# A change to a kernel

A Trainium2 kernel in raw Bass. Each change is traced through the code before it is run; then its result is given, and at the end why.

## The inputs

From the reference program:

~~~python
kernel_name = 'mk_decoder_preln_d1_seqx_r4_4a2bb2'
~~~

The reference program's inputs, by name, type and shape:

~~~text
x: float32 [16, 256, 256]
ctx_1024: float32 [16, 77, 256]
L0_attn_w_cq: float32 [256, 96]
L0_attn_g_qnorm: float32 [96]
L0_attn_w_dq_nope: float32 [96, 512]
L0_attn_w_dq_rope: float32 [96, 1024]
L0_attn_w_ckv: float32 [256, 32]
L0_attn_g_kvnorm: float32 [32]
L0_attn_w_dk_nope: float32 [32, 512]
L0_attn_w_dv: float32 [32, 512]
L0_attn_w_krope: float32 [256, 64]
L0_attn_w_imp: float32 [256, 1]
L0_attn_w_selk: float32 [256, 1536]
L0_attn_w_selv: float32 [256, 512]
L0_attn_w_wink: float32 [256, 1536]
L0_attn_w_winv: float32 [256, 512]
L0_attn_w_gate: float32 [256, 3]
L0_attn_w_proj: float32 [512, 256]
L0_xattn_Wq: float32 [256, 256]
L0_xattn_bq: float32 [256]
L0_xattn_Wk: float32 [256, 256]
L0_xattn_bk: float32 [256]
L0_xattn_Wv: float32 [256, 256]
L0_xattn_bv: float32 [256]
L0_xattn_Wo: float32 [256, 256]
L0_xattn_bo: float32 [256]
L0_ffn_w_gate: float32 [768, 256]
L0_ffn_w_up: float32 [768, 256]
L0_ffn_w_down: float32 [256, 768]
~~~

## The kernel

This version passes the check below. Parts that the changes do not touch are left out, as marked.

~~~python
from contextlib import ExitStack
import numpy as np
import concourse.bass as bass
from concourse import mybir
ALU = mybir.AluOpType
ACT = mybir.ActivationFunctionType
AX = mybir.AxisListType
F32 = mybir.dt.float32
BF16 = mybir.dt.bfloat16
P = 128
B, T, C = 16, 256, 256
TT, CT = T // P, C // P
HEADS, GROUP = 16, 4
GROUPS = HEADS // GROUP
PART = 32
# ... lines 16 to 18 left out
KEEP = 64
QL, KVL = 96, 32
LC = QL + KVL + 3
CTX = 77
XD = C // HEADS
XH = P // XD
INNER = 768
IT = INNER // P
# ... lines 27 to 43 left out
    def __init__(self, sem, per, first=0):
        self.sem, self.per, self.first = sem, per, first
    def wait(self, eng, b, k):
        assert k + self.first > 0
        eng.wait_ge(self.sem, b * self.per + k + self.first)
    def wait_all(self, eng, passes):
        eng.wait_ge(self.sem, passes * self.per + self.first)
def build(nc, io):
    with ExitStack() as outer:
        x1_dram = nc.dram_tensor("x1_scratch", (B, P, TT * C), F32, kind="Internal").ap()
        h_dram = nc.dram_tensor("h_scratch", (B, P, CT * T), F32, kind="Internal").ap()
        x2_dram = nc.dram_tensor("x2_scratch", (B, P, TT * C), F32, kind="Internal").ap()
# ... lines 56 to 61 left out
def self_attention(nc, io, x1_dram, ident, hmax):
    with ExitStack() as ctx:
# ... lines 64 to 67 left out
        def prime(eng, *signals):
            for s in signals:
                eng.sem_inc(s.sem, s.first)
# ... lines 71 to 80 left out
        w_proj = sb("w_proj", [P, GROUPS, C])
# ... lines 82 to 86 left out
        before = sb("before", [P, TT, T])
# ... lines 88 to 91 left out
        xin = sb("xin", [P, TT, C])
        xres = sb("x_residual", [P, TT, C])
# ... lines 94 to 97 left out
        xn = sb("xn", [P, TT, C])
# ... lines 99 to 131 left out
        x1 = sb("x1", [P, TT, C])
        ps = ctx.enter_context(nc.psum_tensor("ps", [P, 8, 512], F32))
# ... lines 134 to 152 left out
        s_xnT_ps = signal("xnT_ps", 1)
# ... lines 154 to 196 left out
        ahead = {
            4: ([], ["stats"]),
            6: ([], ["norm"]),
# ... lines 200 to 255 left out
        def _(sp):
            prime(sp, *s_group, s_out)
# ... lines 258 to 294 left out
        def _(pe):
            prime(pe, s_selT_ps)
            pe.wait_ge(s_w.sem, 16 * len(loads))
            pe.wait_ge(s_init.sem, 5)
            def normed_transposes(b):
# ... lines 300 to 303 left out
                m.then_inc(s_xnT_ps.sem, 1)
# ... lines 305 to 448 left out
            def projection(b):
                s_o.wait(pe, b, GROUPS)
                for i in range(TT):
                    for g in range(GROUPS):
                        m = pe.matmul(bO[:, i * C:(i + 1) * C], OT[:, g, i * P:(i + 1) * P], w_proj[:, g, :],
# ... lines 454 to 472 left out
        def _(act):
# ... lines 474 to 487 left out
            def take(todo):
                for b, step in todo:
                    if step == "xnT":
                        s_xnT_ps.wait(act, b, 1)
# ... lines 492 to 505 left out
                    elif step in ("value0", "value1", "value2", "value3", "value4"):
                        k = int(step[5:])
                        s_v_ps.wait(act, b, k + 1)
                        rows = KEEP if k == 4 else P
                        copy(V[0:rows, k, :], bM[0:rows, :], s_v)
# ... lines 511 to 546 left out
        def _(pool):
            prime(pool, s_rot)
# ... lines 549 to 555 left out
            def inverse_root(b, k, out, src, n, ready, done):
                ready.wait(pool, b, k)
                pool.tensor_tensor(out, src, minus_half[:, 0:n], ALU.pow).then_inc(done.sem, 1)
            def rotate(b, k, out, width):
                s_mul.wait(pool, b, k + 1)
                pool.tensor_tensor(out, rot1[:, :, 0:width], rot2[:, :, 0:width], ALU.add)\
                    .then_inc(s_rot.sem, 1)
            def take(todo):
                for b, step in todo:
                    if step == "stats":
                        inverse_root(b, 1, rstd[:, :], vareps[:, :], TT, s_ve, s_rstd)
                    elif step == "ms":
                        inverse_root(b, 4, rlat[:, :, :].rearrange("p a b -> p (a b)"),
# ... lines 569 to 580 left out
            def scale(b, h):
                s_coef.wait(pool, b, h + 1)
                pool.tensor_tensor(held[:, 1 + h % 2:2 + h % 2], minus_half[:, 0:1], minus_half[:, 1:2], ALU.add)
# ... lines 584 to 601 left out
        def _(dve):
            prime(dve, s_x1, s_xn)
# ... lines 604 to 607 left out
            def statistics(b):
# ... lines 609 to 616 left out
                dve.tensor_scalar(vareps[:, :], meanvar[:, :, 1], LN_EPS, None, ALU.add).then_inc(s_ve.sem, 1)
            def norm(b):
# ... lines 619 to 623 left out
            def mean_squares(b):
                s_lat.wait(dve, b, 1)
                s_rot.wait(dve, b, 0)
                for k, (i, n, a, z) in enumerate(latent_parts):
                    if k:
                        s_ms.wait(dve, b, k)
                    dve.tensor_tensor_reduce(sq[:, 0, 0:z - a], lat[:, i, a:z], lat[:, i, a:z],
                                             1.0 / (z - a), RMS_EPS, ALU.mult, ALU.add,
# ... lines 632 to 637 left out
            def own_importance(b):
                s_srow.wait(dve, b, 1)
                for i in range(TT):
                    dve.tensor_tensor_reduce(junk[:, i, 0:P], srow[:, i * P:(i + 1) * P], ident[:, :], 1.0,
                                             0.0, ALU.mult, ALU.add, scol[:, i:i + 1]).then_inc(s_rankop.sem, 1)
            def ties(b):
# ... lines 644 to 647 left out
                for i in range(TT):
                    s_rankop.wait(dve, b, 3 + i)
                    dve.tensor_tensor_reduce(junk[:, i, :], junk[:, i, :], before[:, i, :], 1.0, 0.0,
                                             ALU.mult, ALU.add, tie[:, i:i + 1]).then_inc(s_rankop.sem, 1)
            def larger(b):
# ... lines 653 to 656 left out
                for i in range(TT):
                    s_rankop.wait(dve, b, 7 + i)
                    dve.tensor_reduce(cnt[:, i:i + 1], junk[:, i, :], AX.X, ALU.add)\
                        .then_inc(s_rankop.sem, 1)
                for i in range(TT):
                    s_rankop.wait(dve, b, 9 + i)
                    dve.tensor_scalar(chosen[:, i:i + 1], cnt[:, i:i + 1], tie[:, i:i + 1], KEEP - 0.5,
                                      ALU.add, ALU.is_lt).then_inc(s_chosen.sem, 1)
# ... lines 665 to 690 left out
            takes = {"stats": statistics, "norm": norm, "ms": mean_squares, "nlat": normed_latents,
# ... lines 692 to 708 left out
                            .then_inc(s_gate.sem, 1)
                    elif step == "krope":
                        s_kr_ps.wait(dve, b, 1)
                        products(b, 0, halves, rope_k, T, scale=1.0 / HEADS)
                    elif isinstance(step, tuple) and step[1] != 1:
                        group_products(b, *step)
            def maxima(b, h):
                S = head_scores(h)
                s_s.wait(dve, b, h + 1)
                if h >= 2:
                    s_exp.wait(dve, b, 6 * (h - 1))
                m = nmax[:, h % 2, :]
                both = lambda at, n, apart: S[:, at:at + 2 * apart].rearrange("p (a k) -> p a k", k=apart)[:, :, 0:n]
                dve.tensor_reduce(m[:, 0:2], both(S1, T, T + KEEP), AX.X, ALU.max, negate=True)\
                    .then_inc(s_max.sem, 1)
                dve.tensor_reduce(m[:, 3:5], both(S0, P, P + KEEP), AX.X, ALU.max, negate=True)\
                    .then_inc(s_max.sem, 1)
                sel = S[:, S1 + T:S0 + P + KEEP].rearrange("p (a k) -> p a k", k=KEEP)
                dve.tensor_reduce(m[:, 2:6:3], sel[:, 0:8:7, :], AX.X, ALU.max, negate=True)\
                    .then_inc(s_max.sem, 1)
            def coefficients(b, h):
                s_exp.wait(dve, b, 6 * (h + 1))
                if h >= 2:
                    s_pn.wait(dve, b, 6 * (h - 1))
                if h == 0:
                    s_gate.wait(dve, b, 2)
                dve.reciprocal(rinv[:, h % 2, :], rsum[:, h % 2, :]).then_inc(s_rinv.sem, 1)
                s_rinv.wait(dve, b, h + 1)
                dve.tensor_tensor(coef[:, h % 2, :].rearrange("p (a k) -> p a k", a=2),
                                  rinv[:, h % 2, :].rearrange("p (a k) -> p a k", a=2),
                                  gate[:, :].unsqueeze(1).to_broadcast([P, 2, 3]), ALU.mult)\
                    .then_inc(s_coef.sem, 1)
            def evacuate(b, h):
                s_pt_ps.wait(dve, b, h + 1)
                dve.tensor_copy(PT[:, h % GROUP, 0:2 * T], b4).then_inc(s_pta.sem, 1)
            def row(b, nxt):
                for h in range(SLOTS):
                    take(steps(b, h, 0, nxt))
                    if h < HEADS:
                        maxima(b, h)
                    take(steps(b, h, 1, nxt))
                    if 1 <= h <= HEADS:
                        coefficients(b, h - 1)
                    if LAG <= h < HEADS + LAG:
                        evacuate(b, h - LAG)
                s_proj.wait(dve, b, 1)
                s_xres.wait(dve, b, 16)
                s_out.wait(dve, b, 0)
                dve.tensor_tensor(x1[:, :, :].rearrange("p a b -> p (a b)"), bO,
                                  xres[:, :, :].rearrange("p a b -> p (a b)"), ALU.add).then_inc(s_x1.sem, 1)
            take([(0, s) for s in first_row])
            with dve.Fori(0, B - 1) as b:
                row(b, True)
            row(B - 1, False)
def cross_attention(nc, io, x1_dram, h_dram, x2_dram, ident, hmax):
    with ExitStack() as ctx:
        def sb(name, shape, dt=F32):
            return ctx.enter_context(nc.sbuf_tensor(name, shape, dt))
        def two(name, shape):
            return [sb(name + "_%d" % r, shape) for r in range(2)]
        def signals(name, per=1, first=0):
            return [Signal(ctx.enter_context(nc.semaphore("s_%s_%d" % (name, r))), per, first)
                    for r in range(2)]
        def prime(eng, *pairs):
            for pair in pairs:
                for s in pair:
                    eng.sem_inc(s.sem, s.first)
        w_x = sb("w_x", [P, 4, CT, C])
        own16 = sb("own16", [P, XH])
        xb = sb("xb", [P, 2, CT])
        xrow = sb("xrow", [P, 2, C])
        minus_half = sb("minus_half2", [P, TT])
        x1 = two("x1", [P, TT, C])
        x1b = two("x1b", [P, TT, C])
        ctxT = two("ctxT", [P, CT, CTX])
        stats = two("stats2", [P, 2, TT, 6])
        meanvar = two("meanvar2", [P, 2, TT, 2])
        vareps = two("vareps2", [P, 2, TT])
        rstd = two("rstd2", [P, 2, TT])
        held = two("held2", [P, 1])
# ... lines 789 to 794 stand in the diff
        nmax2 = two("nmax2", [P, HEADS])
        P2 = two("P2", [P, TT, HEADS, CTX])
        rs2 = two("rs2", [P, TT, HEADS])
        ri2 = two("ri2", [P, TT, HEADS])
        PT2 = two("PT2", [P, HEADS, T])
        O2T = two("O2T", [P, CT, T])
        x2 = two("x2", [P, TT, C])
        hT = two("hT", [P, CT, T])
        hm = two("hm", [P, 1])
        ps = ctx.enter_context(nc.psum_tensor("ps_x", [P, 8, 512], F32))
        bank = lambda r, n: ps[:, 4 * r + n, :]
        loads = [(w_x, "w_x"), (own16, "own16"), (xb, "xb"), (xrow, "xrow")]
        s_w = ctx.enter_context(nc.semaphore("s_x_weights"))
        s_init = ctx.enter_context(nc.semaphore("s_x_init"))
        s_in = signals("x1_loaded", 32)
        s_ln = [signals("x_ln_ops_1", 5), signals("x_ln_ops_2", 5)]
# ... lines 811 to 831 stand in the diff
        s_hm = signals("h_max", 1)
        s_hmax = Signal(ctx.enter_context(nc.semaphore("s_h_running_max")), 2, first=1)
        s_out = signals("x_stored", 32, first=1)
        PAIRS = B // 2
        STAGES = 10
        def rows(eng, early, first, second):
            def period(old, new, nxt):
                for k in range(STAGES):
                    for row, stages in ((old, second), (new, first), (nxt, early)):
                        if row:
                            for step in stages.get(k, []):
                                step(*row)
            period(None, None, (0, 0))
            period(None, (0, 0), (0, 1))
            with eng.Fori(0, PAIRS - 1) as b:
                period((b, 0), (b, 1), (b + 1, 0))
                period((b, 1), (b + 1, 0), (b + 1, 1))
            period((PAIRS - 1, 0), (PAIRS - 1, 1), None)
            period((PAIRS - 1, 1), None, None)
        def tile(step, i):
            return lambda b, r: step(b, r, i)
        block = ctx.enter_context(nc.Block())
        @block.sync
        def _(sp):
            prime(sp, s_out)
            for tile, name in loads:
                dims = len(tile.shape)
                dst = tile[:, :] if dims == 2 else tile[:, :, :] if dims == 3 else tile[:, :, :, :]
                sp.dma_start(dst, io[name]).then_inc(s_w, 16)
            def load(b, r):
                s_x1b[r].wait(sp, b, 0)
                sp.dma_start(x1[r][:, :, :].rearrange("p a b -> p (a b)"),
                             x1_dram[bass.ds(2 * b + r, 1)].rearrange("o p c -> p (o c)"))\
                    .then_inc(s_in[r].sem, 16)
                s_kv_ps[r].wait(sp, b, 0)
                sp.dma_start(ctxT[r][:, :, :], io["ctxT"][bass.ds(2 * b + r, 1)].rearrange(
                    "o (i p) c -> p (o i) c", p=P)).then_inc(s_in[r].sem, 16)
            def store(b, r):
                s_x2[r].wait(sp, b, 1)
                sp.dma_start(x2_dram[bass.ds(2 * b + r, 1)].rearrange("o p c -> p (o c)"),
                             x2[r][:, :, :].rearrange("p a b -> p (a b)")).then_inc(s_out[r].sem, 16)
                s_xnT[1][r].wait(sp, b, 1)
                sp.dma_start(h_dram[bass.ds(2 * b + r, 1)].rearrange("o p c -> p (o c)"),
                             hT[r][:, :, :].rearrange("p a b -> p (a b)")).then_inc(s_out[r].sem, 16)
            for r in range(2):
                load(0, r)
            with sp.Fori(0, PAIRS - 1) as b:
                for r in range(2):
                    load(b + 1, r)
                    store(b, r)
            for r in range(2):
                store(PAIRS - 1, r)
            for r in range(2):
# ... lines 885 to 904 stand in the diff
                    s_o2[r].wait(pe, b, 0)
                for i in range(TT):
                    for c in range(CT):
                        m = pe.transpose(bank(r, 2)[:, c * T + i * P:c * T + (i + 1) * P],
                                         xn[r][:, k, i, c * P:(c + 1) * P], ident[:, :])
                m.then_inc(s_xnT_ps[k][r].sem, 1)
            def queries(b, r):
                s_xnT[0][r].wait(pe, b, 1)
                s_x2[r].wait(pe, b, 0)
                for f in range(CT):
                    for c in range(CT):
                        m = pe.matmul(bank(r, 3)[:, f * T:(f + 1) * T], w_x[:, 0, c, f * P:(f + 1) * P],
                                      xnT[r][:, c, :], start=(c == 0), stop=(c == CT - 1))
                m.then_inc(s_q2_ps[r].sem, 1)
            def scores(b, r, i):
                if i:
                    s_sub2[r].wait(pe, b, 2 * i)
# ... lines 922 to 928 stand in the diff
                        m = pe.matmul(bank(r, 2 * f + n)[:, 0:4 * CTX], q2[r][:, f, i * P:(i + 1) * P],
                                      Kbd[r][:, f, 4 * n:4 * n + 4, :].rearrange("p a b -> p (a b)"),
                                      start=True, stop=True)
                m.then_inc(s_s2[r].sem, 1)
            def probs_transposes(b, r, i):
                s_n2[r].wait(pe, b, i + 1)
                s_sub2[r].wait(pe, b, 4)
                for n in range(4):
                    k = 4 * i + n
                    if k >= 2:
                        s_t2[r].wait(pe, b, k - 1)
                    for m4 in range(4):
                        m = pe.transpose(bank(r, n % 2)[0:CTX, m4 * P:(m4 + 1) * P],
                                         P2[r][:, i, 4 * n + m4, :], ident[:, :])
# ... lines 943 to 948 stand in the diff
                        m = pe.matmul(bank(r, 2)[32 * j:32 * (j + 1), f * T:(f + 1) * T],
                                      Vz[r][:, pair, w, :, :].rearrange("p a b -> p (a b)"),
                                      PT2[r][0:CTX, 2 * pair + w, :], start=(w == 0 and f == 0), stop=(w == 1),
                                      skip_group_check=True)
                m.then_inc(s_o2_ps[r].sem, 1)
            def output(b, r):
                s_o2[r].wait(pe, b, 1)
                for i in range(TT):
                    for f in range(CT):
# ... lines 958 to 964 stand in the diff
        @block.scalar
        def _(act):
            prime(act, s_t2, s_o2, s_xnT[1])
            def copy(out, src, sig):
                act.activation(out, src, ACT.Copy).then_inc(sig.sem, 1)
            def normed(b, r, k):
                s_xnT_ps[k][r].wait(act, b, 1)
                if k:
                    s_out[r].wait(act, b, 0)
                copy((hT if k else xnT)[r][:, :, :].rearrange("p a b -> p (a b)"), bank(r, 2), s_xnT[k][r])
            def exps(b, r, i):
                s_sub2[r].wait(act, b, 2 * i + 2)
                p = P2[r][:, i, :, :].rearrange("p h k -> p (h k)")
                act.activation(p, p, ACT.Exp).then_inc(s_e2[r].sem, 1)
            def evacuate(b, r, i):
                for n in range(4):
                    s_t2_ps[r].wait(act, b, 4 * i + n + 1)
                    copy(PT2[r][0:CTX, 4 * n:4 * n + 4, i * P:(i + 1) * P],
                         bank(r, n % 2)[0:CTX, :].rearrange("p (h t) -> p h t", h=4), s_t2[r])
            def heads_out(b, r):
                s_o2_ps[r].wait(act, b, 1)
                copy(O2T[r][:, :, :].rearrange("p a b -> p (a b)"), bank(r, 2), s_o2[r])
            rows(act, {7: [tile(normed, 0)]},
                 {3: [tile(exps, 0)], 5: [tile(exps, 1)]},
                 {3: [tile(evacuate, 0)], 5: [tile(evacuate, 1)], 6: [heads_out], 9: [tile(normed, 1)]})
        @block.gpsimd
        def _(pool):
            prime(pool, s_x1b)
            for r in range(2):
                pool.memset(Vz[r][:, :, :, :, :], 0.0).then_inc(s_init, 1)
            pool.memset(minus_half[:, :], -0.5).then_inc(s_init, 1)
            pool.wait_ge(s_w, 16 * len(loads))
            pool.wait_ge(s_init, 3)
            def inverse_root(b, r, k):
                s_ln[k][r].wait(pool, b, 5)
                pool.tensor_tensor(rstd[r][:, k, :], vareps[r][:, k, :], minus_half[:, :], ALU.pow)\
                    .then_inc(s_rstd[k][r].sem, 1)
            def biased(b, r):
                s_in[r].wait(pool, b, 32)
                s_x2[r].wait(pool, b, 0)
                s_xn[0][r].wait(pool, b, 2)
                pool.tensor_tensor(x1b[r][:, :, :], x1[r][:, :, :],
                                   xrow[:, 1:2, :].to_broadcast([P, TT, C]), ALU.add)\
                    .then_inc(s_x1b[r].sem, 1)
            def blocks(b, r):
                s_kv[r].wait(pool, b, 1)
                for f in range(CT):
# ... lines 1012 to 1028 stand in the diff
            def statistics(b, r, k):
                src = (x2 if k else x1)[r]
                (s_x2 if k else s_in)[r].wait(dve, b, 1 if k else 32)
                for i in range(TT):
                    dve.bn_stats(stats[r][:, k, i, :], src[:, i, :]).then_inc(s_ln[k][r].sem, 1)
                s_ln[k][r].wait(dve, b, 2)
                dve.tensor_copy(held[r][:, 0:1], stats[r][:, k, 0, 0:1])
                for i in range(TT):
                    dve.bn_aggr(meanvar[r][:, k, i, :], stats[r][:, k, i, :]).then_inc(s_ln[k][r].sem, 1)
                s_ln[k][r].wait(dve, b, 4)
                dve.tensor_scalar(vareps[r][:, k, :], meanvar[r][:, k, :, 1], LN_EPS, None, ALU.add)\
                    .then_inc(s_ln[k][r].sem, 1)
            def norm(b, r, k):
                src = (x2 if k else x1)[r]
                s_rstd[k][r].wait(dve, b, 1)
                s_xnT_ps[k][r].wait(dve, b, 0)
                for i in range(TT):
                    dve.tensor_scalar(xn[r][:, k, i, :], src[:, i, :], meanvar[r][:, k, i, 0:1], rstd[r][:, k, i:i + 1],
                                      ALU.subtract, ALU.mult).then_inc(s_xn[k][r].sem, 1)
# ... lines 1048 to 1063 stand in the diff
                    m = dve.tensor_scalar(q2[r][:, f, :], bank(r, 3)[:, f * T:(f + 1) * T], xb[:, 0, f:f + 1],
                                          XD ** -0.5, ALU.add, ALU.mult)
                m.then_inc(s_q2[r].sem, 1)
            def shift(b, r, i):
                s_s2[r].wait(dve, b, i + 1)
                S = ps[:, 4 * r:4 * r + 4, 0:4 * CTX].rearrange("p f (h k) -> p f h k", k=CTX)
                dve.tensor_reduce(nmax2[r][:, :].rearrange("p (f h) -> p f h", f=4), S, AX.X, ALU.max,
                                  negate=True).then_inc(s_sub2[r].sem, 1)
                s_sub2[r].wait(dve, b, 2 * i + 1)
                dve.tensor_tensor(P2[r][:, i, :, :].rearrange("p (f h) k -> p f h k", f=4), S,
                                  nmax2[r][:, :].rearrange("p (f h) -> p f h", f=4).unsqueeze(3)
                                  .to_broadcast([P, 4, 4, CTX]), ALU.add).then_inc(s_sub2[r].sem, 1)
            def sums(b, r, i):
                s_e2[r].wait(dve, b, i + 1)
                dve.tensor_reduce(rs2[r][:, i, :], P2[r][:, i, :, :], AX.X, ALU.add).then_inc(s_r2[r].sem, 1)
                s_r2[r].wait(dve, b, 2 * i + 1)
                dve.reciprocal(ri2[r][:, i, :], rs2[r][:, i, :]).then_inc(s_r2[r].sem, 1)
            def residual(b, r):
                s_y2_ps[r].wait(dve, b, 1)
                s_x1b[r].wait(dve, b, 1)
                s_out[r].wait(dve, b, 0)
                dve.tensor_tensor(x2[r][:, :, :].rearrange("p a b -> p (a b)"), bank(r, 3),
                                  x1b[r][:, :, :].rearrange("p a b -> p (a b)"), ALU.add)\
                    .then_inc(s_x2[r].sem, 1)
            def largest(b, r):
                s_xn[1][r].wait(dve, b, 2)
                dve.tensor_reduce(hm[r][:, :], xn[r][:, 1, :, :].rearrange("p a b -> p (a b)"), AX.X, ALU.max,
                                  apply_absolute_value=True).then_inc(s_hm[r].sem, 1)
# ... lines 1092 to 1101 stand in the diff
            return ctx.enter_context(nc.sbuf_tensor(name, shape, dt))
        def signal(name, per=1, first=0):
            return Signal(ctx.enter_context(nc.semaphore("s_" + name)), per, first)
        def prime(eng, *signals):
            for s in signals:
                eng.sem_inc(s.sem, s.first)
        NB = INNER * C // P // BLK
        WC = INNER * C // P
        G = sb("G", [P, B, IT * T])
        wT = [sb("wgT", [P, CT, INNER]), sb("wuT", [P, CT, INNER]), sb("wdT", [P, IT, C])]
        wn = sb("wn", [P, WC])
        wq = sb("wq", [P, WC])
        wmax = sb("wmax", [P, NB])
        wscale = sb("wscale", [P, NB])
        winv = sb("winv", [P, NB])
        hin = sb("hin", [P, 2, CT * T])
        hq = sb("hq", [P, 2, CT * T])
        ubuf = sb("ubuf", [P, 2, IT * T])
        t1 = sb("t1", [P, IT * T])
        t2 = sb("t2", [P, IT * T])
        t3 = sb("t3", [P, IT * T])
        am = sb("am", [P, IT, 2])
        amc = sb("amc", [P, 2])
        held = sb("held3", [P, 1])
        run = sb("run", [P, 4])
        tot = sb("tot", [P, 5])
        sc = sb("sc", [P, 5])
        raw = sb("raw", [P, 5])
        inv = sb("inv", [P, 5])
        tmp = sb("tmp", [P, 5])
        xres = sb("xres", [P, 2, TT * C])
        yout = sb("yout", [P, 2, TT * C])
        ps = ctx.enter_context(nc.psum_tensor("ps2", [P, 8, 512], F32))
        GATE, UP, PROD, OUTQ, INP = range(5)
        s_wn = signal("w_loaded", 0)
        s_wop = signal("w_ops", 0)
        s_wt_ps = signal("wT_ps", 0)
        s_wt = signal("wT", 0)
        s_tot = signal("total_max", 0)
        s_sc = signal("scale_ops", 0)
        s_zero = signal("zeroed", 0)
        s_h = signal("h_loaded", 32)
        s_hr = signal("h_raised", 2, first=1)
        s_hq = signal("h_quantised", 2, first=1)
        s_gu_ps = signal("gu_ps", 2 * IT, first=1)
        s_gu = signal("gu_copied", 2 * IT, first=1)
        s_gum = signal("gu_max", 2 * IT, first=1)
        s_amc = signal("a_block_max", 2)
        s_run_a = signal("a_running", 2)
        s_ust = signal("u_stored", 32, first=1)
        s_gr = signal("g_raised", 1)
        s_gq = signal("g_quantised", 1)
        s_sig = signal("sigmoid", 1)
        s_sr = signal("sigmoid_raised", 1)
        s_sqz = signal("sigmoid_quantised", 1)
        s_gp = signal("g_product", 1, first=1)
        s_bm = signal("b_block_max", 1)
        s_run_b = signal("b_running", 1)
        s_u = signal("u_loaded", 16)
        s_ur = signal("u_raised", 1, first=1)
        s_uq = signal("u_quantised", 1)
        s_pr = signal("p_raised", 1)
        s_pq = signal("p_quantised", 1)
        s_op = signal("o_product", 1, first=1)
        s_cm = signal("c_block_max", 1)
        s_run_c = signal("c_running", 1)
        s_or = signal("o_raised", 2)
        s_oq = signal("o_quantised", 2)
        s_xr = signal("x_loaded2", 32)
        s_y_ps = signal("y_ps", 4, first=1)
        s_y = signal("y", 4, first=1)
        s_yst = signal("y_stored", 32, first=1)
        block = ctx.enter_context(nc.Block())
        names = ["ffn_gate", "ffn_up", "ffn_down"]
        def at_block(eng_block):
            return G[:, bass.ds(eng_block, 1), :].rearrange("p o c -> p (o c)")
        @block.sync
        def _(sp):
            prime(sp, s_ust, s_yst)
            for n, name in enumerate(names):
# ... lines 1182 to 1222 left out
        def _(pe):
            prime(pe, s_gu_ps, s_y_ps)
            for n in range(3):
                pe.wait_ge(s_wop.sem, 8 * (n + 1))
                rows, cols = ((IT, CT), (IT, CT), (CT, IT))[n]
                w = wq[:, :].rearrange("p (r c) -> p r c", r=rows)
                order = [(r, c) for c in range(cols) for r in range(rows)]
# ... lines 1230 to 1255 left out
            with pe.Fori(0, B // 2) as bb:
                for k in range(2):
                    s_oq.wait(pe, bb, k + 1)
                    for i in range(TT):
# ... lines 1260 to 1262 left out
                        for it in range(IT):
                            m = pe.matmul(ps[:, n, 0:C], (t2, t3)[k][:, it * T + i * P:it * T + (i + 1) * P],
# ... lines 1265 to 1269 left out
        def _(act):
            prime(act, s_gu, s_hr, s_ur)
# ... lines 1272 to 1312 left out
        def _(dve):
            prime(dve, s_gp, s_gum, s_hq, s_op, s_y)
            for n in range(3):
# ... lines 1316 to 1331 left out
                op(dve.tensor_scalar(wq[:, :], wq[:, :], MAGIC, None, ALU.add))
# ... lines 1333 to 1431 left out
            with dve.Fori(0, B // 2) as bb:
# ... lines 1433 to 1439 left out
                for k in range(2):
                    for i in range(TT):
                        s_y_ps.wait(dve, bb, 2 * k + i + 1)
                        dve.scalar_tensor_tensor(yout[:, k, i * C:(i + 1) * C], ps[:, 2 * k + i, 0:C],
                                                 sc[:, OUTQ:OUTQ + 1], xres[:, k, i * C:(i + 1) * C],
                                                 ALU.mult, ALU.add).then_inc(s_y.sem, 1)
def _layouts(i):
    f = np.float32
    def rows(w):
        return w.reshape(w.shape[0] // P, P, -1).transpose(1, 0, 2)
# ... lines 1450 to 1472 left out
    return {
        "x": a["x"],
        "ctxT": a["ctx_1024"].transpose(0, 2, 1),
        "w_lat": rows(np.concatenate([att("w_cq"), att("w_ckv"), att("w_gate")[:, GATE_ORDER]], axis=1)),
        "w_imp": rows(np.tile(att("w_imp"), (1, P))),
        "w_win": rows(split(att("w_wink"))),
        "w_sel": rows(split(att("w_selk"))),
        "w_winv": rows(att("w_winv")),
        "w_selv": rows(att("w_selv")),
# ... lines 1482 to 1484 left out
        "w_kr": rows(np.concatenate([np.tile(kr[:, :PART], (1, GROUP)), np.tile(kr[:, PART:], (1, GROUP))], 1)),
        "w_proj": rows(att("w_proj")),
        "w_x": np.stack([rows(xat(n).T) for n in ("Wq", "Wk", "Wv", "Wo")], axis=1),
# ... lines 1488 to 1495 left out
        "own16": (p[:, None] // XD == np.arange(XH)[None, :]).astype(f),
        "meanw": np.full((P, P), 1.0 / T, f),
        "xb": np.stack([xat("bq").reshape(CT, P).T, xat("bk").reshape(CT, P).T], axis=1),
        "xrow": np.stack([np.tile(xat("bv"), (P, 1)), np.tile(xat("bo"), (P, 1))], axis=1),
        "ident": np.eye(P, dtype=f),
        "ffn_gate": rows(a["L0_ffn_w_gate"]).reshape(P, -1),
        "ffn_up": rows(a["L0_ffn_w_up"]).reshape(P, -1),
        "ffn_down": rows(a["L0_ffn_w_down"]).reshape(P, -1),
    }
def kernel(**inputs):
# ... lines 1506 to 1511 left out
    io["out"] = nc.dram_tensor("out", (B, T, C), F32, kind="ExternalOutput").ap()
# ... lines 1513 to 1515 left out
~~~

## The check

Each version is built for the chip and then run in the instruction-level simulator with its race detector on. The run must end, and the outputs must be finite and agree with the reference within bounds. A version can fail by a data race, a semaphore race, a deadlock, NaN or inf, wrong values, a read of memory that it has not written, or a refusal by the build. The simulator fills memory that was never written with NaN and refuses most reads of bytes that still belong to an earlier tile. The race detector takes semaphore waits and drains, with what follows from them, as order. Queue order serves between TensorE's matmuls and transposes, except in the row-tile case below; on another engine it does not order a compute instruction's write after an earlier compute instruction's read, whatever the distance. It also counts as data races, when nothing orders them, two engines on one PSUM bank and 32-partition quadrant, reads included; two matmuls from different row tiles of one tiling mode into one bank and quadrant; and two Pool instructions in which different Q7 cores both read or both write the same 16 partitions, the cores being counted from each operand's start partition. A wait on an engine's compute instruction covers its earlier compute instructions. Most reads of SBUF or PSUM bytes last written under another tensor's name are refused, padding included.

## Change 1, to the kernel above

~~~diff
--- before.py
+++ after.py
@@ -789,6 +789,7 @@
         xn = two("xn2", [P, 2, TT, C])
         xnT = two("xnT2", [P, CT, T])
         kT2 = two("kT2", [P, CT, CTX])
+        v2 = two("v2", [CTX, C])
         Kbd = two("Kbd", [P, CT, XH, CTX])
         Vz = two("Vz", [CTX, HEADS // 2, 2, 2, XD])
         q2 = two("q2", [P, CT, T])
@@ -811,21 +812,21 @@
         s_rstd = [signals("x_rstd_1", 1), signals("x_rstd_2", 1)]
         s_xn = [signals("x_normed_1", 2), signals("x_normed_2", 2)]
         s_x1b = signals("x1_biased", 1, first=1)
-        s_kv_ps = signals("xkv_ps", 2, first=1)
+        s_kv_ps = signals("xkv_ps", 1, first=1)
         s_kv = signals("xkv", 2)
-        s_kbd = signals("xk_blocks", 1)
+        s_kbd = signals("xkv_blocks", 2)
         s_xnT_ps = [signals("xT_ps_1", 1, first=1), signals("xT_ps_2", 1, first=1)]
         s_xnT = [signals("xT_1", 1), signals("xT_2", 1, first=1)]
         s_q2_ps = signals("xq_ps", 1)
         s_q2 = signals("xq", 1)
         s_s2 = signals("xscores", 2)
-        s_sub2 = signals("xshifted", 4)
+        s_sub2 = signals("xshifted", 4, first=1)
         s_e2 = signals("xexp", 2)
         s_r2 = signals("xsum", 4)
         s_n2 = signals("xprobs", 2)
         s_t2_ps = signals("xprobsT_ps", 8)
         s_t2 = signals("xprobsT", 8, first=1)
-        s_o2_ps = signals("xheads_ps", 1)
+        s_o2_ps = signals("xheads_ps", 1, first=1)
         s_o2 = signals("xheads_out", 1, first=1)
         s_y2_ps = signals("xproj_ps", 1)
         s_x2 = signals("x2", 1, first=1)
@@ -885,20 +886,21 @@
                 s_out[r].wait_all(sp, PAIRS)
         @block.tensor
         def _(pe):
-            prime(pe, s_kv_ps, *s_xnT_ps)
+            prime(pe, s_kv_ps, s_o2_ps, *s_xnT_ps)
             pe.wait_ge(s_w, 16 * len(loads))
             def context(b, r):
                 s_in[r].wait(pe, b, 32)
-                s_t2[r].wait(pe, b, 0)
+                s_sub2[r].wait(pe, b, 0)
                 for f in range(CT):
                     for c in range(CT):
-                        m = pe.matmul(bank(r, 0)[:, f * P:f * P + CTX], w_x[:, 1, c, f * P:(f + 1) * P],
-                                      ctxT[r][:, c, :], start=(c == 0), stop=(c == CT - 1))
-                m.then_inc(s_kv_ps[r].sem, 1)
+                        pe.matmul(bank(r, 3)[:, f * P:f * P + CTX], w_x[:, 1, c, f * P:(f + 1) * P],
+                                  ctxT[r][:, c, :], start=(c == 0), stop=(c == CT - 1))
                 for c in range(CT):
-                    m = pe.matmul(bank(r, 1)[0:CTX, 0:C], ctxT[r][:, c, :], w_x[:, 2, c, :],
+                    m = pe.matmul(bank(r, 3)[0:CTX, T:T + C], ctxT[r][:, c, :], w_x[:, 2, c, :],
                                   start=(c == 0), stop=(c == CT - 1))
                 m.then_inc(s_kv_ps[r].sem, 1)
+            def context_read(b, r):
+                s_kv[r].wait(pe, b, 2)
             def transposes(b, r, k):
                 s_xn[k][r].wait(pe, b, 2)
                 if k == 0:
@@ -922,7 +924,7 @@
                 else:
                     s_q2[r].wait(pe, b, 1)
                     s_kbd[r].wait(pe, b, 1)
-                    s_kv[r].wait(pe, b, 2)
+                    s_t2[r].wait(pe, b, 0)
                     s_xnT[1][r].wait(pe, b, 0)
                 for f in range(CT):
                     for n in range(2):
@@ -943,6 +945,7 @@
                     m.then_inc(s_t2_ps[r].sem, 1)
             def values(b, r):
                 s_t2[r].wait(pe, b, 8)
+                s_kbd[r].wait(pe, b, 2)
                 for w in range(2):
                     for pair in range(HEADS // 2):
                         j, f = pair % 4, pair // 4
@@ -958,7 +961,7 @@
                         m = pe.matmul(bank(r, 3)[:, i * C:(i + 1) * C], O2T[r][:, f, i * P:(i + 1) * P],
                                       w_x[:, 3, f, :], start=(f == 0), stop=(f == CT - 1))
                 m.then_inc(s_y2_ps[r].sem, 1)
-            rows(pe, {6: [context], 7: [tile(transposes, 0)], 8: [queries]},
+            rows(pe, {2: [context], 6: [context_read], 7: [tile(transposes, 0)], 8: [queries]},
                  {0: [tile(scores, 0)], 4: [tile(scores, 1)]},
                  {3: [tile(probs_transposes, 0)], 5: [tile(probs_transposes, 1)], 6: [values], 7: [output],
                   9: [tile(transposes, 1)]})
@@ -1012,17 +1015,25 @@
                     m = pool.tensor_tensor(Kbd[r][:, f, :, :], kT2[r][:, f:f + 1, :].to_broadcast([P, XH, CTX]),
                                            own16[:, :].unsqueeze(2).to_broadcast([P, XH, CTX]), ALU.mult)
                 m.then_inc(s_kbd[r].sem, 1)
+            def value_pairs(b, r):
+                s_kv[r].wait(pool, b, 2)
+                s_o2_ps[r].wait(pool, b, 0)
+                pairs = lambda a, w: a.rearrange("p (a w d) -> p a w d", w=2, d=XD)[:, :, w, :]
+                for w in range(2):
+                    m = pool.tensor_tensor(Vz[r][:, :, w, w, :], pairs(v2[r][:, :], w),
+                                           pairs(xrow[0:CTX, 0, :], w), ALU.add)
+                m.then_inc(s_kbd[r].sem, 1)
             def normalise(b, r, i):
                 s_r2[r].wait(pool, b, 2 * i + 2)
                 pool.tensor_tensor(P2[r][:, i, :, :], P2[r][:, i, :, :],
                                    ri2[r][:, i, :].unsqueeze(2).to_broadcast([P, HEADS, CTX]), ALU.mult)\
                     .then_inc(s_n2[r].sem, 1)
-            rows(pool, {4: [tile(inverse_root, 0)], 6: [blocks]},
-                 {3: [biased]},
-                 {1: [tile(normalise, 0)], 2: [tile(normalise, 1)], 7: [tile(inverse_root, 1)]})
+            rows(pool, {4: [tile(inverse_root, 0), blocks], 6: [value_pairs]},
+                 {3: [biased], 6: [tile(normalise, 0)], 8: [tile(normalise, 1)]},
+                 {7: [tile(inverse_root, 1)]})
         @block.vector
         def _(dve):
-            prime(dve, s_x2)
+            prime(dve, s_x2, s_sub2)
             dve.sem_inc(s_hmax.sem, s_hmax.first)
             dve.wait_ge(s_w, 16 * len(loads))
             dve.wait_ge(s_init, 3)
@@ -1048,16 +1059,10 @@
             def context(b, r):
                 s_kv_ps[r].wait(dve, b, 1)
                 for f in range(CT):
-                    m = dve.tensor_scalar(kT2[r][:, f, :], bank(r, 0)[:, f * P:f * P + CTX], xb[:, 1, f:f + 1],
+                    m = dve.tensor_scalar(kT2[r][:, f, :], bank(r, 3)[:, f * P:f * P + CTX], xb[:, 1, f:f + 1],
                                           None, ALU.add)
                 m.then_inc(s_kv[r].sem, 1)
-                s_kv_ps[r].wait(dve, b, 2)
-                for w in range(2):
-                    m = dve.tensor_tensor(
-                        Vz[r][:, :, w, w, :],
-                        bank(r, 1)[0:CTX, 0:C].rearrange("p (a w d) -> p a w d", w=2, d=XD)[:, :, w, :],
-                        xrow[0:CTX, 0, :].rearrange("p (a w d) -> p a w d", w=2, d=XD)[:, :, w, :], ALU.add)
-                m.then_inc(s_kv[r].sem, 1)
+                dve.tensor_copy(v2[r][:, :], bank(r, 3)[0:CTX, T:T + C]).then_inc(s_kv[r].sem, 1)
             def queries(b, r):
                 s_q2_ps[r].wait(dve, b, 1)
                 for f in range(CT):
@@ -1092,10 +1097,9 @@
                 s_hm[r].wait(dve, b, 1)
                 s_hmax.wait(dve, b, r)
                 dve.tensor_tensor(hmax[:, :], hmax[:, :], hm[r][:, :], ALU.max).then_inc(s_hmax.sem, 1)
-            rows(dve, {4: [tile(statistics, 0)], 6: [tile(norm, 0), context], 8: [queries]},
-                 {3: [tile(shift, 0)], 5: [tile(shift, 1)]},
-                 {1: [tile(sums, 0)], 2: [tile(sums, 1)], 7: [residual, tile(statistics, 1)],
-                  9: [tile(norm, 1), largest]})
+            rows(dve, {4: [tile(statistics, 0), context], 6: [tile(norm, 0)], 8: [queries]},
+                 {3: [tile(shift, 0)], 5: [tile(shift, 1)], 6: [tile(sums, 0), tile(sums, 1)]},
+                 {7: [residual, tile(statistics, 1)], 9: [tile(norm, 1), largest]})
 def feed_forward(nc, io, h_dram, x2_dram, u_dram, ident, hmax):
     with ExitStack() as ctx:
         def sb(name, shape, dt=F32):
~~~

### Trace

1. Hunks in order.
   - A new SBUF pair `v2` [77, 256].
   - `s_kv_ps` goes from 2 to 1 per row, `s_kbd` from 1 to 2. `s_sub2` and `s_o2_ps` gain `first=1`.
   - TensorE `context` moves to bank 3 (keys in columns 0–76 and 128–204, values in 256–511), waits `s_sub2` instead of `s_t2`, and increments once. `context_read` is new.
   - `scores` trades its `s_kv` wait for `s_t2`; `values` gains an `s_kbd` wait.
   - TensorE stages: `context` at 2, `context_read` at 6.
   - Pool gains `value_pairs`. `blocks` moves to stage 4, and `normalise` moves into the row's own period at 6 and 8.
   - DVE primes `s_sub2`, copies `v2`, runs `context` at stage 4 and both `sums` at stage 6.

2. Frame. Row n is `nxt` in period n-1, `new` in period n and `old` in period n+1. Row n and row n+2 share r, so in any period `old` and `nxt` share four banks and all buffers.

3. Do the counts agree? `s_kv_ps`: prime 1, one increment per row. `s_kv_ps[r].wait(dve, b, 1)` asks b+2, the prime plus contexts 0..b. The load's `wait(sp, b, 0)` asks b+1, so `ctxT` is refilled after context b-1. `s_sub2`: DVE primes 1 and adds 4 per row. `wait(pe, b, 0)` asks 4b+1: b=0 passes on the prime, b=1 needs 5, b=7 needs 29. Its other waits go through `Signal.wait` and shift equally. `s_o2_ps` is primed by TensorE; `heads_out` asks b+2. `s_kbd` rises once in `blocks` and once in `value_pairs`, both on Pool in queue order, so 2b+1 means keys and 2b+2 both. No count can be met by a different engine's increment.

4. Bank 3 before `context`. Its last users on this r are scores/shift of the old row. Period 1 stage 2, row 2 (b=1): `s_sub2[r].wait(pe, b, 0)` needs 5, both shifts of row 0, done by DVE in period 0 stage 5. Every DVE read of banks 0–3 is therefore complete.

5. Bank 3 after `context`. DVE reads it at stage 4. In between TensorE writes banks 0 and 1 of this r (`probs_transposes`), bank 2 (`values`), and scores 1 into the other r's banks. Then `output` of the old row writes bank 3 at stage 7. Does something hold it? `s_kv[r].wait(pe, b, 2)` in `context_read`, stage 6, stands ahead on the same queue. `queries` follows at stage 8 behind `s_x2[r].wait(pe, b, 0)`, the old residual. Bank 3 never has two engines unordered.

6. Accumulation bits. Three groups in bank 3 are each finished (c=0 start, c=1 stop) before the next `start` clears bits. The Trainium skill's PSUM page says a first matmul clears bits and not data, and only open groups suffer; none is open. The last column is 512, exactly the bank's end.

7. Banks 0–2 under scores. The dropped `s_t2` wait reappears at `s_t2[r].wait(pe, b, 0)` in scores 0, covering all eight evacuations of the former row. Bank 2 is covered by `s_xnT[1][r].wait(pe, b, 0)`. Scores no longer waits `s_kv`, but `context_read` ran earlier in TensorE's queue.

8. `Vz`. Its new writer is Pool. Former readers: `values` of row b-1, met by `s_o2_ps[r].wait(pool, b, 0)` = b+1. New reader: `values` b waits `s_kbd` 2b+2. Zero blocks come from Pool's memsets, covered by `pool.wait_ge(s_init, 3)`. The two adds write different elements, with all operands starting at partition 0, so each core keeps its own partitions.

9. `v2` reuse is the awkward one. DVE `context` for row 2 overwrites `v2[0]` in period 1 stage 4, while `values` of row 0, the direct waiter on `s_kbd` 2, runs only at stage 6 of that period. Does anything else order Pool's read of row 0 (period -1 stage 6) before it? In period 0 stage 4 Pool issues `inverse_root` for row 1, later in its queue; DVE `norm` of row 1, period 0 stage 6, executes `s_rstd[k][r].wait(dve, b, 1)`. A wait on an engine's compute instruction covers its earlier compute instructions, so the read is finished before DVE goes on. The same distance holds in a middle trip (rows 6, 7, 8) and for the last pair (rows 12, 13, 14).

10. `kT2` and `Kbd`. `kT2` for row 2 follows `blocks` of row 0 through `s_kbd`, scores, shift. `Kbd` for row 2 is written after `s_kv`, which follows TensorE `context`, which followed row 0's scores and shifts. Both are ordered.

11. Moved `sums` and `normalise`. `P2` passes shift → `s_sub2` → exps → `s_e2` → sums → `s_r2` → normalise → `s_n2` → transposes. A new shift overwrites `P2` after `s_s2`, behind the former row's transposes in TensorE's queue. `ri2` of row 2 is written in period 2 stage 6; Pool read row 0's in period 0 stages 6 and 8, ahead of row 2's `inverse_root` in period 1 stage 4, which DVE awaited in period 1. That chain also puts `rs2` behind the former reciprocal, since normalise waited for it.

12. Could the new stage order lock? Scores 0, context (needs prior-period shifts and the load), then DVE statistics and context at 4, Pool inverse_root and blocks at 4. DVE shift 1 at 5 needs scores 1 at stage 4. Act's exps 1 follows evacuate 1 of the old row, whose `s_n2` was raised in the former period. DVE sums at 6 then proceed. Pool's `value_pairs` at 6 needs `values` of the old row, which needs Act stage 5 and a Pool increment two periods old. Pool's stage-7 root needs DVE stage 7, which needs `output`, and that needs Act stage 6. The load of row 2b+2 needs only `biased` of row 2b and stores of the period before. No cycle appears; the tail periods drop `nxt` from all engines alike.

13. Legality and space. Pool adds SBUF operands only, [77, 8, 16] on each side; `v2` is written under its own name before being read. DVE copies fp32 from PSUM. Growth is 2 KiB per partition in a phase whose listed buffers sum to roughly 117 KiB.

14. Weighing. No fault remains on the printed lines. The riskiest access is DVE's overwrite of `v2`, closed indirectly by `s_rstd[k][r].wait(dve, b, 1)` in the intervening row's norm; next is bank 3, closed by `context_read`. The forecast is a pass.

Verdict before the run: it passes the check (chance of passing: 90 in 100).

### Result

The version passed the check.

## Why change 1 passed

A near version deadlocked:

~~~text
DeadlockException: Deadlock detected!
simulate(): machine quiescent with 35 timeline(s) still parked — deadlock:
  core 0 I-3571: parked on SemWait { wait: SyncWait { sync_type: semaphore, id: 210, ant_name: Some("s_x2_0"), wait_mode: sem_ge_reg, wait_value: None, wait_reg: Some("PE_tmp_3568") }, receive_overhead_ns: 29 }
  core 0 I-3986: parked on SemWait { wait: SyncWait { sync_type: semaphore, id: 200, ant_name: Some("s_xprobsT_ps_0"), wait_mode: sem_ge_reg, wait_value: None, wait_reg: Some("Activation_tmp_3983") }, receive_overhead_ns: 8 }
[cut]
~~~

From that version to this one:

~~~diff
--- before.py
+++ after.py
@@ -821,5 +821,5 @@
         s_q2 = signals("xq", 1)
         s_s2 = signals("xscores", 2)
-        s_sub2 = signals("xshifted", 4)
+        s_sub2 = signals("xshifted", 4, first=1)
         s_e2 = signals("xexp", 2)
         s_r2 = signals("xsum", 4)
@@ -891,5 +891,5 @@
             def context(b, r):
                 s_in[r].wait(pe, b, 32)
-                s_x2[r].wait(pe, b, 0)
+                s_sub2[r].wait(pe, b, 0)
                 for f in range(CT):
                     for c in range(CT):
@@ -1034,5 +1034,5 @@
         @block.vector
         def _(dve):
-            prime(dve, s_x2)
+            prime(dve, s_x2, s_sub2)
             dve.sem_inc(s_hmax.sem, s_hmax.first)
             dve.wait_ge(s_w, 16 * len(loads))
~~~

The riskiest place is TensorE's early `context`, moved to stage 2 and into bank 3. There row n is `nxt` while row n-2, on the same four banks, is `old` and has yet to run `output` and `residual`.

`s_sub2[r].wait(pe, b, 0)` asks 4b+1. For row 2 that is 5: DVE's prime and the four shift increments of row 0, raised a period earlier. Bank 3's former readers are then finished, and nothing later on TensorE's queue is needed. `context_read` holds bank 3 until DVE has read it, before `output` writes there.

The near version waited `s_x2[r].wait(pe, b, 0)`, which asks b+1. For row 2 that is 2, while only the prime has arrived. The second increment comes from row 0's `residual`, stage 7 of the same period, which needs `s_y2_ps` from `output`, behind `context` on TensorE's in-order queue. The message shows TensorE's wait on `s_x2_0` and Activation parked on `s_xprobsT_ps_0`, whose transposes likewise stand behind `context`. Row 2 as the first stop is likely; the register's value is not printed. The rule comes from the code: a wait must not need work later in its own queue. In the passing kernel `queries` makes the same `s_x2` wait safely at stage 8, after `output`.

The trace in hindsight. The forecast was right. Step 4 decided it: the wait needs 5, the prime and four increments raised in period 0. Step 5 closes bank 3 with `context_read`, and step 12 finds no cycle. Two statements are false. Step 6: "The last column is 512"; the slice `T:T + C` ends at column 511, as step 1 has it. Step 12: "needs only `biased` of row 2b and stores of the period before"; the `ctxT` load also waits `s_kv_ps[r].wait(sp, b, 0)`, the former row's `context`, which lies well before and closes no cycle. The run settles the doubts about `v2` and the stage order in the simulator; a chip was not run.

To carry over. When a stage moves earlier on an in-order queue, check that each wait it carries is met by work issued before it, not by a later stage of the older row in the same period. Then find which instruction holds the reused PSUM bank until the new reader is done.
